# A change to a kernel

A Trainium2 kernel in raw Bass. Each change is traced through the code before it is run; then its result is given, and at the end why.

## The reference

~~~python
import numpy as np
import jax
import jax.numpy as jnp
def _softmax(x, axis=-1):
    return jax.nn.softmax(x, axis=axis)
def _gelu(x):
    return jax.nn.gelu(x, approximate=True)
def _silu(x):
    return jax.nn.silu(x)
def _sigmoid(x):
    return jax.nn.sigmoid(x)
def _layernorm(x, axis=-1, eps=1e-05):
    m = jnp.mean(x, axis=axis, keepdims=True)
    v = jnp.var(x, axis=axis, keepdims=True)
    return (x - m) / jnp.sqrt(v + eps)
def _scatter_add(tgt, idx, src, axis=0):
    return tgt.at[idx].add(src)
def _segment_sum(src, seg, n):
    return jax.ops.segment_sum(src, seg, n)
kernel_name = 'mk_seq_preln_d1_jaxref_r8_078685'
def setup_inputs(seed: int=0):
    np.random.seed(seed)
    _w = jnp.asarray
    def _L0_attn_setup():
        import jax, jax.numpy as jnp
        import numpy as np
        E = 128
        H = 16
        D = E // H
        WIN = 32
        STRIDE = 128
        G = 1
        B = 2
        L = 4097
        key = jax.random.key(seed)
        ks = jax.random.split(key, 9)
        s = 0.02
        return {'hidden_states': jax.random.normal(ks[0], (B, L, E), jnp.float32), 'Wq': jax.random.normal(ks[1], (E, E), jnp.float32) * s, 'bq': jnp.zeros((E,), jnp.float32), 'Wk': jax.random.normal(ks[2], (E, E), jnp.float32) * s, 'bk': jnp.zeros((E,), jnp.float32), 'Wv': jax.random.normal(ks[3], (E, E), jnp.float32) * s, 'bv': jnp.zeros((E,), jnp.float32), 'Wo': jax.random.normal(ks[4], (E, E), jnp.float32) * s, 'bo': jnp.zeros((E,), jnp.float32)}
    _L0_attn_in = _L0_attn_setup()
    def _L0_ffn_setup():
        import jax, jax.numpy as jnp
        import numpy as np
        NUM_EXPERTS = 8
        TOP_K = 2
        key = jax.random.key(seed)
        ks = jax.random.split(key, 5)
        B, L, E, H, N = (2, 256, 128, 256, NUM_EXPERTS)
        return {'x': jax.random.normal(ks[0], (B, L, E), dtype=jnp.float32), 'gate_kernel': jax.random.normal(ks[1], (E, N), dtype=jnp.float32) / np.sqrt(E), 'w0_kernel': jax.random.normal(ks[2], (N, E, H), dtype=jnp.float32) / np.sqrt(E), 'w1_kernel': jax.random.normal(ks[3], (N, E, H), dtype=jnp.float32) / np.sqrt(E), 'wo_kernel': jax.random.normal(ks[4], (N, H, E), dtype=jnp.float32) / np.sqrt(H)}
    _L0_ffn_in = _L0_ffn_setup()
    _d = {'L0_attn_hidden_states': _L0_attn_in['hidden_states'], 'L0_attn_Wq': _L0_attn_in['Wq'], 'L0_attn_bq': _L0_attn_in['bq'], 'L0_attn_Wk': _L0_attn_in['Wk'], 'L0_attn_bk': _L0_attn_in['bk'], 'L0_attn_Wv': _L0_attn_in['Wv'], 'L0_attn_bv': _L0_attn_in['bv'], 'L0_attn_Wo': _L0_attn_in['Wo'], 'L0_attn_bo': _L0_attn_in['bo'], 'L0_ffn_gate_kernel': _L0_ffn_in['gate_kernel'], 'L0_ffn_w0_kernel': _L0_ffn_in['w0_kernel'], 'L0_ffn_w1_kernel': _L0_ffn_in['w1_kernel'], 'L0_ffn_wo_kernel': _L0_ffn_in['wo_kernel']}
    _x0 = _d['L0_attn_hidden_states']
    _d['L0_attn_hidden_states'] = jax.random.normal(jax.random.fold_in(jax.random.key(seed), 1), (32, 256, 128), dtype=_x0.dtype)
    del _x0
    return _d
def reference(L0_attn_hidden_states, L0_attn_Wq, L0_attn_bq, L0_attn_Wk, L0_attn_bk, L0_attn_Wv, L0_attn_bv, L0_attn_Wo, L0_attn_bo, L0_ffn_gate_kernel, L0_ffn_w0_kernel, L0_ffn_w1_kernel, L0_ffn_wo_kernel):
    def _L0_attn_ref(hidden_states, Wq, bq, Wk, bk, Wv, bv, Wo, bo):
        import jax, jax.numpy as jnp
        import numpy as np
        E = 128
        H = 16
        D = E // H
        WIN = 32
        STRIDE = 128
        G = 1
        B = 2
        L = 4097
        b, seq_len, e = hidden_states.shape
        scale = 1.0 / jnp.sqrt(jnp.asarray(D, hidden_states.dtype))
        q = (hidden_states @ Wq + bq).reshape(b, seq_len, H, D)
        k = (hidden_states @ Wk + bk).reshape(b, seq_len, H, D)
        v = (hidden_states @ Wv + bv).reshape(b, seq_len, H, D)
        qg = q[:, :G]
        gw = jnp.einsum('bghd,bshd->bhgs', qg, k) * scale
        gp = jax.nn.softmax(gw, axis=-1)
        gctx = jnp.einsum('bhgs,bshd->bghd', gp, v).reshape(b, G, e)
        ql, kl, vl = (q[:, G:], k[:, G:], v[:, G:])
        Lc = seq_len - G
        num_windows = max(1, (Lc - WIN) // STRIDE + 1)
        starts = jnp.arange(num_windows) * STRIDE
        widx = starts[:, None] + jnp.arange(WIN)
        qw = ql[:, widx]
        kw = kl[:, widx]
        vw = vl[:, widx]
        aw = jnp.einsum('bwqhd,bwkhd->bwhqk', qw, kw) * scale
        ap = jax.nn.softmax(aw, axis=-1)
        ctx = jnp.einsum('bwhqk,bwkhd->bwqhd', ap, vw)
        ctx = ctx.reshape(b, num_windows * WIN, e)
        flat = widx.reshape(-1)
        local = jnp.zeros((b, Lc, e), hidden_states.dtype).at[:, flat].add(ctx)
        counts = jnp.zeros((Lc,), hidden_states.dtype).at[flat].add(1.0)
        counts = jnp.maximum(counts, 1.0)
        local = local / counts[None, :, None]
        out = jnp.concatenate([gctx, local], axis=1)
        return out @ Wo + bo
    def _L0_ffn_ref(x, gate_kernel, w0_kernel, w1_kernel, wo_kernel):
        import jax, jax.numpy as jnp
        import numpy as np
        NUM_EXPERTS = 8
        TOP_K = 2
        B, L, E = x.shape
        gate_logits = jnp.einsum('ble,en->bln', x, gate_kernel)
        top_k_weights, top_k_indices = jax.lax.top_k(gate_logits, TOP_K)
        softmax_probs = jax.nn.softmax(top_k_weights.astype(jnp.float32), axis=-1)
        weights = jnp.zeros_like(gate_logits)
        b_idx = jnp.arange(B)[:, None, None]
        l_idx = jnp.arange(L)[:, None]
        weights = weights.at[b_idx, l_idx, top_k_indices].set(softmax_probs)
        layer_w0 = jnp.einsum('ble,neh->blnh', x, w0_kernel)
        layer_w1 = jnp.einsum('ble,neh->blnh', x, w1_kernel)
        layer_mult = jax.nn.silu(layer_w0) * layer_w1
        intermediate = jnp.einsum('blnh,nhe->blne', layer_mult, wo_kernel)
        output = jnp.einsum('blne,bln->ble', intermediate, weights)
        return output
    x = L0_attn_hidden_states
    x = x + _L0_attn_ref(_layernorm(x, axis=-1), L0_attn_Wq, L0_attn_bq, L0_attn_Wk, L0_attn_bk, L0_attn_Wv, L0_attn_bv, L0_attn_Wo, L0_attn_bo)
    x = x + _L0_ffn_ref(_layernorm(x, axis=-1), L0_ffn_gate_kernel, L0_ffn_w0_kernel, L0_ffn_w1_kernel, L0_ffn_wo_kernel)
    return x
_drawn_inputs = setup_inputs
def setup_inputs(seed=0):
    import zlib
    import numpy as np
    out = dict(_drawn_inputs(seed))
    spreads = {'L0_attn_bq': (0.0, 0.8),
     'L0_attn_bk': (0.0, 0.8),
     'L0_attn_bv': (0.0, 0.317),
     'L0_attn_bo': (0.0, 0.1)}
    factors = {'L0_attn_Wq': 8.0, 'L0_attn_Wk': 8.0, 'L0_attn_Wv': 3.586}
    for name, (base, spread) in spreads.items():
        noise = np.random.default_rng([zlib.crc32(name.encode()), seed]).standard_normal(out[name].shape)
        drawn = base * np.exp(spread * noise) if base else spread * noise
        out[name] = jnp.asarray(drawn.astype(out[name].dtype))
    for name, factor in factors.items():
        out[name] = (out[name] * factor).astype(out[name].dtype)
    return out
~~~

## The kernel

This version passes the check below. Parts that the changes do not touch are left out, as marked.

~~~python
import concourse.bass as bass
from concourse import mybir
from contextlib import ExitStack
def preln_attention_moe_kernel(
    nc: bass.Bass,
    x: bass.AP,
    wq: bass.AP,
    bq: bass.AP,
    wk: bass.AP,
    bk: bass.AP,
    wv: bass.AP,
    bv: bass.AP,
# ... lines 13 to 19 left out
):
# ... lines 21 to 23 left out
    u32 = mybir.dt.uint32
    i32 = mybir.dt.int32
    ALU = mybir.AluOpType
    ACT = mybir.ActivationFunctionType
    AX = mybir.AxisListType
    NSEQ, SEQ, E = x.shape
    NE, _, H = w0.shape
# ... lines 31 to 33 left out
    P = 128
    NB = 4
    TOK = NB * P
    NTOK = NSEQ * SEQ
    NT = NTOK // TOK
    NC = NTOK // P
    NS = TOK // SEQ
    HC = H // P
    HG = HEADS // 4
# ... lines 43 to 64 stand in the diff
            return ctx.enter_context(nc.sbuf_tensor(name, shape, dt))
        def pb(name, shape, dt=fp32):
            return ctx.enter_context(nc.psum_tensor(name, shape, dt))
        def sem(name):
            return ctx.enter_context(nc.semaphore(name))
        ident = sb("ident", [P, P])
# ... lines 71 to 74 left out
        ones_row = sb("ones_row", [1, P])
        ones_b, before_b = sb("ones_b", [P, P], bf16), sb("before_b", [P, P], bf16)
        before = sb("before", [SEG, SEG])
        count_i, count_f = sb("count_i", [P, POS], i32), sb("count_f", [P, POS])
        part_i, part_f = sb("part_i", [P, 1], i32), sb("part_f", [P, 1])
# ... lines 80 to 83 left out
        G = sb("G", [P, NE])
# ... lines 85 to 87 left out
        XP = sb("XP", [P, NC, ROW])
# ... lines 89 to 99 left out
        U = sb("U", [P, NS * GR])
# ... lines 101 to 106 left out
        ws, wp, wpT = (sb(n, [P, TOK]) for n in ("ws", "wp", "wpT"))
        den_rec = sb("den_rec", [P, NB * WIN])
        C = sb("C", [P, NB, P])
# ... lines 110 to 136 stand in the diff
            sem(n) for n in ("pool_consts", "ident_ready", "masks_ready", "dve_consts"))
        wkT_done, wkT_ready, bias_done, bias_ready = (sem(n) for n in ("wkT_done", "wkT_ready", "bias_done", "bias_ready"))
        w_hi_ready, w_lo_ready = sem("w_hi_ready"), sem("w_lo_ready")
        (stats1_ready, scale1_ready, xn1_ready, T1_done, xT_ready, QK_done, q_first_ready, qk_ready,
         V_done, v_heads_ready, q_glob_ready, U_done, U_ready) = (
            sem(n) for n in ("stats1_ready", "scale1_ready", "xn1_ready", "T1_done", "xT_ready", "QK_done",
                             "q_first_ready", "qk_ready", "V_done", "v_heads_ready", "q_glob_ready", "U_done", "U_ready"))
        (S_done, G_done, ws_ready, gshift_ready, wp_ready, pg_ready, wpT_ready, diag_ready, PGT_done, pgT_ready,
         CT_done, C_ready, mix_done, gmix_ready, Z_done, zctx_ready, O_done, x1_ready) = (
            sem(n) for n in ("S_done", "G_done", "ws_ready", "gshift_ready", "wp_ready", "pg_ready", "wpT_ready",
                             "diag_ready", "PGT_done", "pgT_ready", "CT_done", "C_ready", "mix_done", "gmix_ready",
                             "Z_done", "zctx_ready", "O_done", "x1_ready"))
        stats2_ready, scale2_ready, xn2_ready, T2_done, x2T_ready, LG_done, top_ready = (
# ... lines 150 to 159 stand in the diff
                             "hT_ready", "Y_done", "y_ready"))
        def need(eng, s, n):
            if n > 0:
                eng.wait_ge(s, n)
        def has(t):
            return 0 <= t < NT
        def tile_rows(t, c, n):
            return XP[:, t * NB:(t + 1) * NB, c:c + n]
        def batch_at(s):
            for m, tiles in enumerate(BATCHES):
                if tiles[-1] + 2 == s:
                    return m
# ... lines 172 to 177 stand in the diff
        def _(sp):
# ... lines 179 to 193 stand in the diff
            for to, src in ((Bq, bq), (Bk, bk), (Bv, bv)):
                sp.dma_start(to[:], src.rearrange("(p o) -> p o", o=1)).then_inc(small_in, 16)
            sp.dma_start(bias_rows[1:2, :], bo.rearrange("(o e) -> o e", o=1)).then_inc(small_in, 16)
# ... lines 197 to 215 stand in the diff
            def scale1(t):
                pool.wait_ge(stats1_ready, t + 1)
                need(pool, xn1_ready, t)
                g.tensor_tensor(var1[:], mv1[:, :, 1], eps[:], ALU.add)
# ... lines 220 to 224 left out
                g.tensor_scalar(shift1[:], mr1[:], -1.0, None, ALU.mult).then_inc(scale1_ready, 1)
# ... lines 226 to 231 left out
            def spread_q_first(t):
                pool.wait_ge(q_first_ready, t + 1)
                need(pool, G_done, t)
                g.tensor_tensor(q_glob[:], q_first[:].unsqueeze(2).broadcast_to([P, NS, GR]),
# ... lines 236 to 251 stand in the diff
            g.memset(head_mask[:], 1.0)
# ... lines 253 to 255 left out
            g.affine_select(out=ident[:], in_=ident[:], compare_op=ALU.not_equal, fill=1.0, base=0,
# ... lines 257 to 290 left out
            g.affine_select(out=before_b[:], in_=before_b[:], compare_op=ALU.is_ge, fill=0.0, base=-1,
                            pattern=[[1, P]], channel_multiplier=-1)
            g.affine_select(out=before[:], in_=before[:], compare_op=ALU.is_ge, fill=0.0, base=-1,
                            pattern=[[1, SEG]], channel_multiplier=-1)
# ... lines 295 to 304 stand in the diff
                    scale2(s - 2)
                for _n in range(min(2, len(pending))):
                    scatter(*pending.pop(0))
# ... lines 308 to 316 left out
                if m is not None:
                    c0, n = chunks_of(m)
# ... lines 319 to 325 stand in the diff
            s_ = nc.scalar
            def normalise1(t):
                act.wait_ge(scale1_ready, t + 1)
                need(act, mix_done, t - 1)
                for j in range(NB):
                    last = s_.activation(xn1[:, t % 2, j], XP[:, t * NB + j, X1:X1 + E], ACT.Identity,
                                         scale=rstd1[:, j:j + 1], bias=shift1[:, j:j + 1])
                last.then_inc(xn1_ready, 1)
# ... lines 334 to 371 left out
            def keep_mix(t):
                act.wait_ge(mix_done, t + 1)
                need(act, Z_done, t)
                s_.activation(gmix[:], F[:, 5, 0:NS * GR], ACT.Identity).then_inc(gmix_ready, 1)
            def keep_x2T(t):
                act.wait_ge(T2_done, t + 1)
                need(act, LG_done, t)
                s_.activation(x2T[:], F[:, 6], ACT.Identity).then_inc(x2T_ready, 1)
            def tanh(m):
                n = chunks_of(m)[1]
                act.wait_ge(sgap_ready, m + 1)
# ... lines 383 to 406 stand in the diff
            normalise1(0)
            act.wait_ge(wkT_done, 1)
            s_.activation(WkT[:], F[:, 5, 0:P], ACT.Identity).then_inc(wkT_ready, 1)
            act.wait_ge(bias_done, 1)
            s_.activation(bias_rows[0:1, :], F[0:1, 6, 0:E], ACT.Identity).then_inc(bias_ready, 1)
            act.wait_ge(masks_ready, 1)
            for s in range(STEPS):
# ... lines 414 to 427 left out
                if 2 <= s < 2 + NE:
# ... lines 429 to 432 left out
                if has(s + 1):
# ... lines 434 to 448 stand in the diff
            def statistics(t, stats, mv, ready):
                for j in range(NB):
                    v.bn_stats(stats[:, j], XP[:, t * NB + j, X1:X1 + E])
                dve.drain()
                for j in range(NB):
                    last = v.bn_aggr(mv[:, j], stats[:, j])
                last.then_inc(ready, 1)
# ... lines 456 to 519 left out
            def top_two(t, c):
# ... lines 521 to 524 left out
                for j in range(NB):
                    last = v.max_index(top_no[:, c + j], top[:, c + j], F[:, 6, j * NE:(j + 1) * NE])
                last.then_inc(top_ready, 1)
            def classes(m):
                n = chunks_of(m)[1]
                need(dve, rank_done, m)
                dve.drain()
                v.tensor_copy(top_nof[:, 0:n], top_no[:, 0:n, 0:2])
# ... lines 533 to 636 stand in the diff
            for s in range(STEPS):
# ... lines 638 to 661 left out
                if has(s - 1):
# ... lines 663 to 677 stand in the diff
            def turn_x1(t):
                pe.wait_ge(xn1_ready, t + 1)
                need(pe, qk_ready, t)
                for j in range(NB):
                    last = nc.tensor.transpose(F[:, 0, j * P:(j + 1) * P], xn1[:, t % 2, j], ident[:])
                last.then_inc(T1_done, 1)
# ... lines 684 to 756 left out
            def turn_x2(t):
# ... lines 758 to 761 left out
                for j in range(NB):
                    last = nc.tensor.transpose(F[:, 6, j * P:(j + 1) * P], XP[:, t * NB + j, XN:XN + E], ident[:])
                last.then_inc(T2_done, 1)
            def score_experts(t):
                pe.wait_ge(x2T_ready, t + 1)
                for j in range(NB):
                    last = mm(F[:, 6, j * NE:(j + 1) * NE], x2T[:, j * P:(j + 1) * P], G[:], start=True, stop=True)
                last.then_inc(LG_done, 1)
            def rank_tokens(m):
                n = chunks_of(m)[1]
                pe.wait_ge(onehot_ready, m + 1)
                need(pe, dst_ready, m)
                need(pe, base_ready, m)
# ... lines 775 to 835 stand in the diff
            pe.wait_ge(small_in, 9 * 16)
# ... lines 837 to 842 stand in the diff
                    score_global(s - 1)
# ... lines 844 to 862 left out
                    rank_tokens(m)
# ... lines 864 to 880 stand in the diff
    import numpy as _np
# ... lines 882 to 895 left out
~~~

## The check

Each version is built for the chip and then run in the instruction-level simulator with its race detector on. The run must end, and the outputs must be finite and agree with the reference within bounds. A version can fail by a data race, a semaphore race, a deadlock, NaN or inf, wrong values, a read of memory that it has not written, or a refusal by the build. The simulator fills memory that was never written with NaN and refuses most reads of bytes that still belong to an earlier tile.

## Change 1, to the kernel above

~~~diff
--- before.py
+++ after.py
@@ -43,22 +43,27 @@
     QC = WIN + 1
     GR = 32
     ROUND = 12582912.0
-    NK = NE * (NE - 1) // 2
+    WH, NO, XN, WL, TO, X1 = 0, 1, 2, 2 + E, 3 + E, 4 + E
+    ROW = X1 + E
+    NK = 2 * NE
     SEG = 2 * NK
-    XN, X1, WL, WH, NO, ROW = 0, E, 2 * E, 2 * E + 1, 2 * E + 2, 2 * E + 4
     BPC = NC + 1
     CROWS = BPC * P
-    DUMMY = NK * BPC
+    DUMMY = NE * BPC
     NROWS = (DUMMY + 1) * P
-    MAXB = (NTOK + NK * (P - 1)) // P
+    MAXB = (NTOK + (NE - 1) * (P - 1)) // P
+    FULL = (NTOK - (NE - 1) * (P - 1)) // P
     POS = 96
-    FULL = NC - (NK - 1)
-    RING = 8
+    RING = 12
+    AHEAD = 4
+    NUP = 3
     BATCHES = [(2 * i, 2 * i + 1) for i in range(NT // 2 - 1)] + [(NT - 2,), (NT - 1,)]
     MAXC = 2 * NB
     x_v = x.rearrange("s l e -> (s l) e").rearrange("(t j p) e -> t p j e", j=NB, p=P)
     out_rows = out.rearrange("s l e -> (s l) e")
-    rows = nc.dram_tensor("class_rows", (NROWS, ROW), fp32).ap()
+    rows = [nc.dram_tensor("low_rows", (NROWS, ROW - XN), fp32).ap(),
+            nc.dram_tensor("high_rows", (NROWS, WL), fp32).ap()]
+    partial_rows = nc.dram_tensor("partial_rows", (NROWS, E), fp32).ap()
     ctx = ExitStack()
     with ctx:
         def sb(name, shape, dt=fp32):
@@ -110,27 +115,30 @@
         x2T = sb("x2T", [P, TOK])
         top, top_no = sb("top", [P, MAXC, 8]), sb("top_no", [P, MAXC, 8], u32)
         top_nof = sb("top_nof", [P, MAXC, 2])
-        low, high, tri, cls = (sb(n, [P, MAXC]) for n in ("low", "high", "tri", "cls"))
+        pair = sb("pair", [P, MAXC, 2])
         turned, gap, signed_gap, tanh_gap = (sb(n, [P, MAXC]) for n in ("turned", "gap", "signed_gap", "tanh_gap"))
         onehot = sb("onehot", [P, MAXC, NK], bf16)
-        picked, rank = sb("picked", [P, MAXC, NK]), sb("rank", [P, MAXC])
-        base = sb("base", [P, 2, NK])
+        picked, place = sb("picked", [P, MAXC, 2, NE]), sb("place", [P, MAXC, 2])
+        first_place = sb("first_place", [P, 2, NE])
+        base = sb("base", [P, 2, 2, NE])
         dst = sb("dst", [P, NC], u32)
         pad_rows = sb("pad_rows", [P, ROW])
         seg_col = sb("seg_col", [P, 16])
-        vals = sb("vals", [P, 4])
+        same_role = sb("same_role", [SEG, 2])
+        vals = sb("vals", [SEG, 2, 3])
         Z = sb("Z", [SEG, 2, POS])
         pad_at = sb("pad_at", [SEG, 1], i32)
-        table_f = sb("table_f", [POS, 4])
-        block_row = sb("block_row", [POS, 1], i32)
-        block_experts = sb("block_experts", [POS, 2], i32)
+        table_f = sb("table_f", [POS, 2, 3])
+        block_row_f = sb("block_row_f", [POS, 2])
+        block_row = sb("block_row", [POS, 2], i32)
+        block_expert = sb("block_expert", [POS, 2], i32)
         xg = sb("xg", [P, RING, ROW])
-        x_hi, x_lo = sb("x_hi", [P, 2, P], fp32r), sb("x_lo", [P, 2, P], fp32r)
-        sil, hid = sb("sil", [P, 2, 2, H]), sb("hid", [P, 2, 2, H])
-        hT = sb("hT", [P, 2, 2 * H])
+        x_hi, x_lo = sb("x_hi", [P, NUP, P], fp32r), sb("x_lo", [P, NUP, P], fp32r)
+        sil, hid = sb("sil", [P, NUP, H]), sb("hid", [P, NUP, H])
+        hT = sb("hT", [P, 2, H])
         y_out = sb("y_out", [P, RING, E])
         F = pb("F", [P, 8, TOK])
-        UP = F[:, 0:4]
+        UP, HT, XT, Y = F[:, 0:NUP], F[:, 3:5], F[:, 5:7], F[:, 7]
         x_in = [sem(f"x_in{t}") for t in range(NT)]
         small_in, moe_in = sem("small_in"), sem("moe_in")
         pool_consts, ident_ready, masks_ready, dve_consts = (
@@ -150,10 +158,11 @@
             sem(n) for n in ("stats2_ready", "scale2_ready", "xn2_ready", "T2_done", "x2T_ready", "LG_done", "top_ready"))
         onehot_ready, sgap_ready, tanh_ready, rank_done, dst_ready, base_ready = (
             sem(n) for n in ("onehot_ready", "sgap_ready", "tanh_ready", "rank_done", "dst_ready", "base_ready"))
-        scattered, dummy_in, pads_in = sem("scattered"), sem("dummy_in"), sem("pads_in")
+        scattered, dummy_in, pads_in = sem("scattered"), sem("dummy_in"), [sem("pads_in0"), sem("pads_in1")]
         cnt_done, n_ready, cum_done, Z_ready, table_done, table_ready = (
             sem(n) for n in ("cnt_done", "n_ready", "cum_done", "Z_ready", "table_done", "table_ready"))
         xg_in = [sem(f"xg_in{q}") for q in range(RING)]
+        partial_in = [sem(f"partial_in{q}") for q in range(RING)]
         stored = [sem(f"stored{q}") for q in range(RING)]
         XT_done, x_hi_ready, x_lo_ready, UP_done, sil_ready, hid_ready, HT_done, hT_ready, Y_done, y_ready = (
             sem(n) for n in ("XT_done", "x_hi_ready", "x_lo_ready", "UP_done", "sil_ready", "hid_ready", "HT_done",
@@ -172,6 +181,9 @@
             return None
         def chunks_of(m):
             return BATCHES[m][0] * NB, len(BATCHES[m]) * NB
+        def block_of(b):
+            return b // MAXB, b % MAXB
+        NBLK = 2 * MAXB
         STEPS = NT + 2
         block = ctx.enter_context(nc.Block())
         @block.sync
@@ -179,15 +191,27 @@
             def load_x(t):
                 sp.dma_start(tile_rows(t, X1, E), x_v[t]).then_inc(x_in[t], 16)
             def load_block(b):
-                q = b % RING
+                q, (r, i) = b % RING, block_of(b)
                 need(sp, stored[q], b // RING * 16)
-                if b == FULL:
-                    sp.wait_ge(pads_in, NK * 16)
-                row = sp.value_load(block_row[b:b + 1, 0:1], min_val=0, max_val=DUMMY * P)
-                sp.dma_start(xg[:, q], rows[bass.ds(row, P)]).then_inc(xg_in[q], 16)
-            def pad_class(c):
-                row = sp.value_load(pad_at[c:c + 1, 0:1], min_val=0, max_val=DUMMY * P)
-                sp.dma_start(rows[bass.ds(row, P)], pad_rows[:]).then_inc(pads_in, 16)
+                if i == FULL:
+                    sp.wait_ge(pads_in[r], NE * 16 * (r + 1))
+                row = sp.value_load(block_row[i:i + 1, r:r + 1], min_val=0, max_val=DUMMY * P)
+                to = xg[:, q, XN:ROW] if r == 0 else xg[:, q, 0:WL]
+                sp.dma_start(to, rows[r][bass.ds(row, P)]).then_inc(xg_in[q], 16)
+                return row
+            def load_partial(b, row):
+                q, (r, i) = b % RING, block_of(b)
+                if i == 0:
+                    for p in range(RING):
+                        sp.wait_ge(stored[p], ((MAXB - 1 - p) // RING + 1) * 16)
+                sp.dma_start(xg[:, q, X1:ROW], partial_rows[bass.ds(row, P)]).then_inc(partial_in[q], 16)
+            def pad_class(r, e):
+                p = r * NK + e
+                row = sp.value_load(pad_at[p:p + 1, 0:1], min_val=0, max_val=DUMMY * P)
+                src = pad_rows[:, XN:ROW] if r == 0 else pad_rows[:, 0:WL]
+                sp.dma_start(rows[r][bass.ds(row, P)], src).then_inc(pads_in[r], 16)
+                if r == 1:
+                    sp.dma_start(partial_rows[bass.ds(row, P)], pad_rows[:, X1:ROW]).then_inc(pads_in[r], 16)
             load_x(0)
             for to, src in ((Wq, wq), (Wk, wk), (Wv, wv), (Wo, wo), (G, gate)):
                 sp.dma_start(to[:], src).then_inc(small_in, 16)
@@ -197,19 +221,23 @@
             for t in range(1, NT):
                 load_x(t)
             sp.wait_ge(pool_consts, 1)
-            sp.dma_start(rows[DUMMY * P:(DUMMY + 1) * P], pad_rows[:]).then_inc(dummy_in, 16)
-            sp.wait_ge(dummy_in, 16)
+            sp.dma_start(rows[0][DUMMY * P:NROWS], pad_rows[:, XN:ROW]).then_inc(dummy_in, 16)
+            sp.dma_start(rows[1][DUMMY * P:NROWS], pad_rows[:, 0:WL]).then_inc(dummy_in, 16)
+            sp.dma_start(partial_rows[DUMMY * P:NROWS], pad_rows[:, X1:ROW]).then_inc(dummy_in, 16)
+            sp.wait_ge(dummy_in, 3 * 16)
             sp.wait_ge(table_ready, 1)
-            sp.wait_ge(scattered, NC * 16)
-            c = 0
-            for b in range(MAXB):
-                load_block(b)
-                if b >= RING // 2 and c < NK:
-                    pad_class(c)
-                    pad_class(c + 1)
-                    c += 2
+            sp.wait_ge(scattered, 2 * NC * 16)
+            at = {}
+            for b in range(NBLK + AHEAD):
+                if b < NBLK:
+                    at[b] = load_block(b)
+                if b >= MAXB + AHEAD:
+                    load_partial(b - AHEAD, at[b - AHEAD])
+                if AHEAD <= b < AHEAD + NE:
+                    pad_class(0, b - AHEAD)
+                    pad_class(1, b - AHEAD)
             for q in range(RING):
-                sp.wait_ge(stored[q], ((MAXB - 1 - q) // RING + 1) * 16)
+                sp.wait_ge(stored[q], ((NBLK - 1 - q) // RING + 1) * 16)
         @block.gpsimd
         def _(pool):
             g = nc.gpsimd
@@ -236,16 +264,19 @@
                                 head_mask[:].unsqueeze(1).broadcast_to([P, NS, GR]), ALU.mult).then_inc(q_glob_ready, 1)
             def scatter(m, c):
                 pool.wait_ge(dst_ready, m + 1)
-                g.indirect_dma_start(rows, bass.IndirectOffsetOnAxis(ap=dst[:, c:c + 1], axis=0), XP[:, c], None,
+                g.indirect_dma_start(rows[0], bass.IndirectOffsetOnAxis(ap=dst[:, c:c + 1], axis=0), XP[:, c, XN:ROW], None,
                                      bounds_check=NROWS - 1, oob_is_err=False).then_inc(scattered, 16)
+                g.indirect_dma_start(rows[1], bass.IndirectOffsetOnAxis(ap=XP[:, c, TO:TO + 1].bitcast(u32), axis=0),
+                                     XP[:, c, 0:WL], None, bounds_check=NROWS - 1, oob_is_err=False).then_inc(scattered, 16)
             def rest_weights(n):
                 pool.wait_ge(w_hi_ready, n + 1)
                 g.tensor_tensor(W01[:, n, 1], W_in[:, n], W01[:, n, 0], ALU.subtract).then_inc(w_lo_ready, 1)
             def store_block(b):
-                q = b % RING
+                q, (r, i) = b % RING, block_of(b)
                 pool.wait_ge(y_ready, b + 1)
-                g.indirect_dma_start(out_rows, bass.IndirectOffsetOnAxis(ap=xg[:, q, NO:NO + 1].bitcast(u32), axis=0),
-                                     y_out[:, q], None, bounds_check=NTOK - 1, oob_is_err=False).then_inc(stored[q], 16)
+                to, col, last = (partial_rows, TO, NROWS - 1) if r == 0 else (out_rows, NO, NTOK - 1)
+                g.indirect_dma_start(to, bass.IndirectOffsetOnAxis(ap=xg[:, q, col:col + 1].bitcast(u32), axis=0),
+                                     y_out[:, q], None, bounds_check=last, oob_is_err=False).then_inc(stored[q], 16)
             g.memset(half_power[:], -0.5)
             g.memset(eps[:], EPS)
             g.memset(ident[:], 0.0)
@@ -295,10 +326,10 @@
             g.iota(count_i[:], pattern=[[1, POS]], base=0, channel_multiplier=0)
             g.iota(part_i[:], pattern=[[0, 1]], base=0, channel_multiplier=1)
             g.iota(XP[:].bitcast(i32)[:, :, NO], pattern=[[P, NC]], base=0, channel_multiplier=1)
-            g.memset(XP[:, :, NO + 1], 0.0)
             g.memset(pad_rows[:], 0.0)
             pool.drain()
-            g.memset(pad_rows[:].bitcast(u32)[:, NO:NO + 1], NTOK).then_inc(pool_consts, 1)
+            g.memset(pad_rows[:].bitcast(u32)[:, NO:NO + 1], NTOK)
+            g.memset(pad_rows[:].bitcast(u32)[:, TO:TO + 1], NROWS).then_inc(pool_consts, 1)
             pending = []
             for s in range(STEPS):
                 if has(s - 2):
@@ -319,7 +350,7 @@
                     pending += [(m, c) for c in range(c0, c0 + n)]
             for m, c in pending:
                 scatter(m, c)
-            for b in range(MAXB):
+            for b in range(NBLK):
                 store_block(b)
         @block.scalar
         def _(act):
@@ -383,24 +414,24 @@
                 s_.activation(tanh_gap[:, 0:n], signed_gap[:, 0:n], ACT.Tanh).then_inc(tanh_ready, 1)
             def keep_base(m):
                 act.wait_ge(dst_ready, m + 1)
-                s_.activation(base[:], F[:, 7, TOK - NK:TOK].unsqueeze(1).broadcast_to([P, 2, NK]),
-                              ACT.Identity).then_inc(base_ready, 1)
+                total = F[:, 7, TOK - NK:TOK].rearrange("p (r e) -> p r e", e=NE)
+                s_.activation(base[:], total.unsqueeze(2).broadcast_to([P, 2, 2, NE]), ACT.Identity).then_inc(base_ready, 1)
             def split_weights(n):
                 if n == 0:
                     act.wait_ge(moe_in, 3 * 16)
                 s_.activation(W01[:, n, 0], W_in[:, n], ACT.Copy).then_inc(w_hi_ready, 1)
-            def silu(b, e):
-                act.wait_ge(UP_done, 2 * b + e + 1)
-                need(act, hid_ready, 2 * b - 3 + e)
-                s_.activation(sil[:, b % 2, e], UP[:, b % 2 * 2 + e, 0:H], ACT.Silu).then_inc(sil_ready, 1)
+            def silu(b):
+                act.wait_ge(UP_done, b + 1)
+                need(act, hid_ready, b - NUP + 1)
+                s_.activation(sil[:, b % NUP], UP[:, b % NUP, 0:H], ACT.Silu).then_inc(sil_ready, 1)
             def split_x(b):
                 act.wait_ge(XT_done, b + 1)
-                need(act, UP_done, 2 * (b - 1))
-                s_.activation(x_hi[:, b % 2], F[:, 6, 0:P], ACT.Copy).then_inc(x_hi_ready, 1)
+                need(act, UP_done, b - NUP + 1)
+                s_.activation(x_hi[:, b % NUP], XT[:, b % 2, 0:P], ACT.Copy).then_inc(x_hi_ready, 1)
             def keep_hT(b):
                 act.wait_ge(HT_done, b + 1)
                 need(act, Y_done, b - 1)
-                s_.activation(hT[:, b % 2], F[:, 4 + b % 2], ACT.Copy).then_inc(hT_ready, 1)
+                s_.activation(hT[:, b % 2], HT[:, b % 2, 0:H], ACT.Copy).then_inc(hT_ready, 1)
             act.dma_start(W_in[:, :, 0:H], w0.rearrange("n e h -> e n h")).then_inc(moe_in, 16)
             act.dma_start(W_in[:, :, H:2 * H], w1.rearrange("n e h -> e n h")).then_inc(moe_in, 16)
             act.dma_start(W2[:].rearrange("p n c e -> p (n c) e"), w2.rearrange("n (c p) e -> p (n c) e", p=P)).then_inc(moe_in, 16)
@@ -434,15 +465,13 @@
                     normalise1(s + 1)
                 if m is not None:
                     keep_base(m)
-            split_x(0)
-            for b in range(MAXB + 1):
-                if b < MAXB:
-                    silu(b, 0)
-                    silu(b, 1)
-                if b + 1 < MAXB:
-                    split_x(b + 1)
-                if b >= 1:
-                    keep_hT(b - 1)
+            for b in range(-2, NBLK + 2):
+                if b >= 0 and b < NBLK:
+                    silu(b)
+                if b + 2 < NBLK:
+                    split_x(b + 2)
+                if b >= 2:
+                    keep_hT(b - 2)
         @block.vector
         def _(dve):
             v = nc.vector
@@ -533,104 +562,107 @@
                 v.tensor_tensor(gap[:, 0:n], top[:, 0:n, 0], top[:, 0:n, 1], ALU.subtract)
                 dve.drain()
                 a, b = top_nof[:, 0:n, 0], top_nof[:, 0:n, 1]
-                v.tensor_tensor(low[:, 0:n], a, b, ALU.min)
-                v.tensor_tensor(high[:, 0:n], a, b, ALU.max)
+                v.tensor_tensor(pair[:, 0:n, 0], a, b, ALU.min)
+                v.tensor_tensor(pair[:, 0:n, 1], a, b, ALU.max)
                 v.tensor_tensor(turned[:, 0:n], b, a, ALU.is_gt)
                 dve.drain()
-                v.scalar_tensor_tensor(tri[:, 0:n], high[:, 0:n], -1.0, high[:, 0:n], ALU.add, ALU.mult)
                 v.scalar_tensor_tensor(signed_gap[:, 0:n], turned[:, 0:n], -0.5, gap[:, 0:n], ALU.add, ALU.mult).then_inc(sgap_ready, 1)
-                dve.drain()
-                v.scalar_tensor_tensor(cls[:, 0:n], tri[:, 0:n], 0.5, low[:, 0:n], ALU.mult, ALU.add)
-                dve.drain()
-                v.tensor_tensor(onehot[:, 0:n], count_f[:, 0:NK].unsqueeze(1).broadcast_to([P, n, NK]),
-                                cls[:, 0:n].unsqueeze(2).broadcast_to([P, n, NK]), ALU.is_equal).then_inc(onehot_ready, 1)
+                v.tensor_tensor(onehot[:, 0:n].rearrange("p j (r e) -> p (j r) e", e=NE),
+                                count_f[:, 0:NE].unsqueeze(1).broadcast_to([P, 2 * n, NE]),
+                                pair[:, 0:n].rearrange("p j r -> p (j r)").unsqueeze(2).broadcast_to([P, 2 * n, NE]),
+                                ALU.is_equal).then_inc(onehot_ready, 1)
             def places(m):
                 c0, n = chunks_of(m)
                 dve.wait_ge(tanh_ready, m + 1)
                 v.tensor_scalar(XP[:, c0:c0 + n, WL], tanh_gap[:, 0:n], 0.5, 0.5, ALU.mult, ALU.add)
                 v.tensor_scalar(XP[:, c0:c0 + n, WH], tanh_gap[:, 0:n], -0.5, 0.5, ALU.mult, ALU.add)
                 dve.wait_ge(rank_done, m + 1)
-                v.tensor_tensor(picked[:, 0:n], F[:, 7, 0:n * NK].rearrange("p (j c) -> p j c", c=NK), onehot[:, 0:n], ALU.mult)
-                dve.drain()
-                v.tensor_reduce(rank[:, 0:n], picked[:, 0:n], AX.X, ALU.add)
-                dve.drain()
-                v.scalar_tensor_tensor(dst[:, c0:c0 + n], cls[:, 0:n], float(CROWS), rank[:, 0:n], ALU.mult, ALU.add).then_inc(dst_ready, 1)
-            (c_cls, c_part, c_full, c_t, c_hi, c_lo, c_65, c_cnt, c_fl, c_rem, c_n, c_blk, c_cum, c_end, c_a, c_b) = (
-                seg_col[:, i:i + 1] for i in range(16))
+                v.tensor_tensor(picked[:, 0:n].rearrange("p j r e -> p j (r e)"),
+                                F[:, 7, 0:n * NK].rearrange("p (j c) -> p j c", c=NK), onehot[:, 0:n], ALU.mult)
+                dve.drain()
+                v.tensor_reduce(place[:, 0:n], picked[:, 0:n], AX.X, ALU.add)
+                dve.drain()
+                v.tensor_copy(dst[:, c0:c0 + n], place[:, 0:n, 0])
+                v.tensor_copy(XP[:].bitcast(u32)[:, c0:c0 + n, TO], place[:, 0:n, 1]).then_inc(dst_ready, 1)
+            (c_role, c_q, c_part, c_full, c_e, c_first, c_cnt, c_fl, c_rem, c_n, c_blk, c_cum, c_end, c_a, c_b, c_t) = (
+                seg_col[0:SEG, i:i + 1] for i in range(16))
             def segments():
+                pf = part_f[0:SEG]
                 v.tensor_copy(count_f[:], count_i[:])
                 v.tensor_copy(part_f[:], part_i[:])
                 dve.drain()
-                v.tensor_scalar(c_part, part_f[:], float(NK), None, ALU.is_ge)
-                dve.drain()
-                v.scalar_tensor_tensor(c_cls, c_part, -float(NK), part_f[:], ALU.mult, ALU.add)
+                v.tensor_scalar(c_role, pf, float(NK), None, ALU.is_ge)
+                v.tensor_scalar(first_place[:, 0], count_f[:, 0:NE], float(CROWS), None, ALU.mult)
+                v.tensor_scalar(first_place[:, 1], count_f[:, 0:NE], float(CROWS), None, ALU.mult)
+                dve.drain()
+                v.scalar_tensor_tensor(c_q, c_role, -float(NK), pf, ALU.mult, ALU.add)
+                v.tensor_scalar(same_role[:, 0:1], c_role, -1.0, 1.0, ALU.mult, ALU.add)
+                v.tensor_copy(same_role[:, 1:2], c_role)
+                dve.drain()
+                v.tensor_scalar(c_part, c_q, float(NE), None, ALU.is_ge)
+                dve.drain()
+                v.scalar_tensor_tensor(c_e, c_part, -float(NE), c_q, ALU.mult, ALU.add)
                 v.tensor_scalar(c_full, c_part, -1.0, 1.0, ALU.mult, ALU.add)
-                v.memset(c_hi, 1.0)
-                dve.drain()
-                for h in range(2, NE):
-                    v.scalar_tensor_tensor(c_t, c_cls, float(h * (h - 1) // 2), c_hi, ALU.is_ge, ALU.add)
-                    dve.drain()
-                    v.tensor_copy(c_hi, c_t)
-                    dve.drain()
-                v.scalar_tensor_tensor(c_a, c_hi, -1.0, c_hi, ALU.add, ALU.mult)
-                dve.drain()
-                v.scalar_tensor_tensor(c_lo, c_a, -0.5, c_cls, ALU.mult, ALU.add)
-                v.tensor_scalar(c_65, c_cls, float(BPC), None, ALU.mult)
-                v.memset(vals[:, 3:4], 1.0)
-                dve.drain()
-                v.tensor_copy(vals[:, 1:2], c_lo)
-                v.tensor_copy(vals[:, 2:3], c_hi).then_inc(dve_consts, 1)
+                dve.drain()
+                v.tensor_scalar(c_first, c_e, float(BPC), None, ALU.mult)
+                v.tensor_scalar(vals[:, :, 1], same_role[:], c_e, None, ALU.mult)
+                v.tensor_copy(vals[:, :, 2], same_role[:])
+                v.tensor_scalar(before[:, 0:NK], before[:, 0:NK], same_role[:, 0:1], None, ALU.mult)
+                v.tensor_scalar(before[:, NK:SEG], before[:, NK:SEG], same_role[:, 1:2], None, ALU.mult).then_inc(dve_consts, 1)
             def queue():
-                r = slice(0, SEG)
                 dve.wait_ge(cnt_done, 1)
-                v.tensor_copy(c_cnt[r], F[r, 6, 0:1])
-                dve.drain()
-                v.tensor_scalar(c_a[r], c_cnt[r], 1.0 / P, -(P - 1) / (2.0 * P), ALU.mult, ALU.add)
-                dve.drain()
-                v.tensor_scalar(c_b[r], c_a[r], ROUND, None, ALU.add)
-                dve.drain()
-                v.tensor_scalar(c_fl[r], c_b[r], -ROUND, None, ALU.add)
-                dve.drain()
-                v.scalar_tensor_tensor(c_rem[r], c_fl[r], -float(P), c_cnt[r], ALU.mult, ALU.add)
-                v.tensor_tensor(c_t[r], c_fl[r], c_full[r], ALU.mult)
-                v.tensor_tensor(c_a[r], c_fl[r], c_part[r], ALU.mult)
-                dve.drain()
-                v.scalar_tensor_tensor(c_b[r], c_rem[r], 0.0, c_part[r], ALU.is_gt, ALU.mult)
-                v.tensor_tensor(c_blk[r], c_a[r], c_65[r], ALU.add)
-                dve.drain()
-                v.tensor_tensor(c_n[r], c_b[r], c_t[r], ALU.add).then_inc(n_ready, 1)
-                v.scalar_tensor_tensor(pad_at[:], c_65[r], float(P), c_cnt[r], ALU.mult, ALU.add)
+                v.scalar_tensor_tensor(c_cnt, c_first, -float(P), F[0:SEG, 6, 0:1], ALU.mult, ALU.add)
+                v.tensor_copy(pad_at[:], F[0:SEG, 6, 0:1])
+                dve.drain()
+                v.tensor_scalar(c_a, c_cnt, 1.0 / P, -(P - 1) / (2.0 * P), ALU.mult, ALU.add)
+                dve.drain()
+                v.tensor_scalar(c_b, c_a, ROUND, None, ALU.add)
+                dve.drain()
+                v.tensor_scalar(c_fl, c_b, -ROUND, None, ALU.add)
+                dve.drain()
+                v.scalar_tensor_tensor(c_rem, c_fl, -float(P), c_cnt, ALU.mult, ALU.add)
+                v.tensor_tensor(c_t, c_fl, c_full, ALU.mult)
+                v.tensor_tensor(c_a, c_fl, c_part, ALU.mult)
+                dve.drain()
+                v.scalar_tensor_tensor(c_b, c_rem, 0.0, c_part, ALU.is_gt, ALU.mult)
+                v.tensor_tensor(c_blk, c_a, c_first, ALU.add)
+                dve.drain()
+                v.tensor_tensor(c_n, c_b, c_t, ALU.add).then_inc(n_ready, 1)
                 dve.wait_ge(cum_done, 1)
-                v.tensor_copy(c_cum[r], F[r, 6, 1:2])
-                dve.drain()
-                v.tensor_tensor(c_end[r], c_cum[r], c_n[r], ALU.add)
-                v.tensor_scalar(Z[:, 0], count_f[r, :], c_cum[r], None, ALU.is_ge)
-                v.tensor_tensor(c_a[r], c_blk[r], c_cum[r], ALU.subtract)
-                dve.drain()
-                v.scalar_tensor_tensor(Z[:, 1], count_f[r, :], c_end[r], Z[:, 0], ALU.is_lt, ALU.mult)
-                v.tensor_scalar(vals[r, 0:1], c_a[r], -float(DUMMY), None, ALU.add).then_inc(Z_ready, 1)
+                v.tensor_copy(c_cum, F[0:SEG, 6, 1:2])
+                dve.drain()
+                v.tensor_tensor(c_end, c_cum, c_n, ALU.add)
+                v.tensor_scalar(Z[:, 0], count_f[0:SEG, :], c_cum, None, ALU.is_ge)
+                v.tensor_tensor(c_a, c_blk, c_cum, ALU.subtract)
+                dve.drain()
+                v.scalar_tensor_tensor(Z[:, 1], count_f[0:SEG, :], c_end, Z[:, 0], ALU.is_lt, ALU.mult)
+                v.tensor_scalar(c_b, c_a, -float(DUMMY), None, ALU.add)
+                dve.drain()
+                v.tensor_scalar(vals[:, :, 0], same_role[:], c_b, None, ALU.mult).then_inc(Z_ready, 1)
                 dve.wait_ge(table_done, 1)
-                v.tensor_copy(table_f[:], F[0:POS, 6, 4:8])
-                dve.drain()
-                v.scalar_tensor_tensor(c_a[0:POS], table_f[:, 3:4], part_f[0:POS], table_f[:, 0:1], ALU.mult, ALU.add)
-                v.tensor_copy(block_experts[:], table_f[:, 1:3])
-                dve.drain()
-                v.tensor_scalar(block_row[:], c_a[0:POS], float(DUMMY), float(P), ALU.add, ALU.mult).then_inc(table_ready, 1)
-            def product(b, e):
-                q = b % RING
-                if e == 0:
-                    dve.wait_ge(xg_in[q], b // RING * 16 + 16)
-                dve.wait_ge(sil_ready, 2 * b + e + 1)
-                need(dve, HT_done, b - 1)
-                v.scalar_tensor_tensor(hid[:, b % 2, e], sil[:, b % 2, e], xg[:, q, WL + e:WL + e + 1],
-                                       UP[:, b % 2 * 2 + e, H:2 * H], ALU.mult, ALU.mult).then_inc(hid_ready, 1)
+                v.tensor_copy(table_f[:], F[0:POS, 6, 8:14].rearrange("p (r c) -> p r c", c=3))
+                dve.drain()
+                v.scalar_tensor_tensor(block_row_f[:], table_f[:, :, 2], part_f[0:POS], table_f[:, :, 0], ALU.mult, ALU.add)
+                v.tensor_copy(block_expert[:], table_f[:, :, 1])
+                dve.drain()
+                v.tensor_scalar(block_row[:], block_row_f[:], float(DUMMY), float(P), ALU.add, ALU.mult).then_inc(table_ready, 1)
+            def product(b):
+                dve.wait_ge(sil_ready, b + 1)
+                need(dve, HT_done, b - NUP + 1)
+                v.tensor_tensor(hid[:, b % NUP], sil[:, b % NUP], UP[:, b % NUP, H:2 * H], ALU.mult).then_inc(hid_ready, 1)
             def rest_x(b):
                 dve.wait_ge(x_hi_ready, b + 1)
-                v.tensor_tensor(x_lo[:, b % 2], F[:, 6, 0:P], x_hi[:, b % 2], ALU.subtract).then_inc(x_lo_ready, 1)
+                v.tensor_tensor(x_lo[:, b % NUP], XT[:, b % 2, 0:P], x_hi[:, b % NUP], ALU.subtract).then_inc(x_lo_ready, 1)
             def keep_y(b):
-                q = b % RING
+                q, (r, i) = b % RING, block_of(b)
                 dve.wait_ge(Y_done, b + 1)
-                v.tensor_tensor(y_out[:, q], xg[:, q, X1:X1 + E], F[:, 7, 0:E], ALU.add).then_inc(y_ready, 1)
+                if r == 0:
+                    dve.wait_ge(xg_in[q], b // RING * 16 + 16)
+                else:
+                    dve.wait_ge(partial_in[q], (b // RING - (MAXB - 1 - q) // RING) * 16)
+                col = WL if r == 0 else WH
+                v.scalar_tensor_tensor(y_out[:, q], Y[:, 0:E], xg[:, q, col:col + 1], xg[:, q, X1:ROW],
+                                       ALU.mult, ALU.add).then_inc(y_ready, 1)
             statistics1(0)
             dve.wait_ge(pool_consts, 1)
             segments()
@@ -663,15 +695,13 @@
                     add_attention(s - 1)
                     statistics2(s - 1)
             queue()
-            rest_x(0)
-            for b in range(MAXB + 2):
-                if b < MAXB:
-                    product(b, 0)
-                    product(b, 1)
-                if b + 1 < MAXB:
-                    rest_x(b + 1)
-                if b >= 2:
-                    keep_y(b - 2)
+            for b in range(-2, NBLK + 3):
+                if b >= 0 and b < NBLK:
+                    product(b)
+                if b + 2 < NBLK:
+                    rest_x(b + 2)
+                if b >= 3:
+                    keep_y(b - 3)
         @block.tensor
         def _(pe):
             mm = nc.tensor.matmul
@@ -775,61 +805,54 @@
                 R = F[:, 7, 0:n * NK].rearrange("p (j c) -> p j c", c=NK)
                 mm(R, before_b[:], onehot[:, 0:n], start=True, stop=False)
                 for d in range(1, n):
-                    mm(R[:, d:n], ones_b[:], onehot[:, 0:n - d], start=False, stop=(d == n - 1 and m == 0))
-                if m > 0:
-                    mm(R, ones_row[:], base[0:1, 0].unsqueeze(1).broadcast_to([1, n, NK]), start=False, stop=True)
+                    mm(R[:, d:n], ones_b[:], onehot[:, 0:n - d], start=False, stop=False)
+                so_far = first_place[0:1] if m == 0 else base[0:1, :, 0]
+                so_far_j = so_far.unsqueeze(1).broadcast_to([1, n, 2, NE])
+                mm(R.rearrange("p j (r e) -> p j r e", e=NE), ones_row[:], so_far_j, start=False, stop=True)
                 total = F[:, 7, TOK - NK:TOK]
                 for j in range(n):
-                    last = mm(total, ones_b[:], onehot[:, j], start=(j == 0), stop=(j == n - 1 and m == 0))
-                if m > 0:
-                    last = mm(total, ones_row[:], base[0:1, 0], start=False, stop=True)
-                last.then_inc(rank_done, 1)
+                    mm(total, ones_b[:], onehot[:, j], start=(j == 0), stop=False)
+                mm(total.rearrange("p (r e) -> p r e", e=NE), ones_row[:], so_far, start=False, stop=True).then_inc(rank_done, 1)
             def queue():
                 pe.wait_ge(base_ready, len(BATCHES))
                 pe.wait_ge(top_ready, NT)
-                mm(F[0:SEG, 6, 0:1], base[0:1].rearrange("p r c -> p (r c)"), ones_row[:, 0:1], start=True, stop=True).then_inc(cnt_done, 1)
+                mm(F[0:SEG, 6, 0:1], base[0:1].rearrange("p r d e -> p (r d e)"), ones_row[:, 0:1], start=True, stop=True).then_inc(cnt_done, 1)
                 pe.wait_ge(n_ready, 1)
-                mm(F[0:SEG, 6, 1:2], before[:], seg_col[0:SEG, 10:11], start=True, stop=True).then_inc(cum_done, 1)
+                mm(F[0:SEG, 6, 1:2], before[:], seg_col[0:SEG, 9:10], start=True, stop=True).then_inc(cum_done, 1)
                 pe.wait_ge(Z_ready, 1)
-                mm(F[0:POS, 6, 4:8], Z[:, 1], vals[0:SEG, :], start=True, stop=True).then_inc(table_done, 1)
+                mm(F[0:POS, 6, 8:14], Z[:, 1], vals[:].rearrange("p r c -> p (r c)"), start=True, stop=True).then_inc(table_done, 1)
                 pe.wait_ge(table_ready, 1)
                 pe.wait_ge(w_lo_ready, NE)
             def turn_x(b):
                 q = b % RING
                 pe.wait_ge(xg_in[q], b // RING * 16 + 16)
-                need(pe, x_lo_ready, b)
-                nc.tensor.transpose(F[:, 6, 0:P], xg[:, q, XN:XN + E], ident[:]).then_inc(XT_done, 1)
+                need(pe, x_lo_ready, b - 1)
+                nc.tensor.transpose(XT[:, b % 2, 0:P], xg[:, q, XN:XN + E], ident[:]).then_inc(XT_done, 1)
             def up(b):
-                experts = [pe.value_load(block_experts[b:b + 1, e:e + 1], min_val=0, max_val=NE - 1) for e in range(2)]
+                r, i = block_of(b)
+                expert = pe.value_load(block_expert[i:i + 1, r:r + 1], min_val=0, max_val=NE - 1)
                 pe.wait_ge(x_lo_ready, b + 1)
-                need(pe, hid_ready, 2 * (b - 1))
+                need(pe, hid_ready, b - NUP + 1)
                 w01 = W01[:].rearrange("p n r h -> p (n r h)")
-                for e in range(2):
-                    hi = w01[:, bass.ds(experts[e] * (4 * H), 2 * H)]
-                    lo = w01[:, bass.ds(experts[e] * (4 * H) + 2 * H, 2 * H)]
-                    to = UP[:, b % 2 * 2 + e]
-                    mm(to, x_hi[:, b % 2], hi, start=True, stop=False)
-                    mm(to, x_hi[:, b % 2], lo, start=False, stop=False)
-                    mm(to, x_lo[:, b % 2], hi, start=False, stop=True).then_inc(UP_done, 1)
-                return experts
+                hi = w01[:, bass.ds(expert * (4 * H), 2 * H)]
+                lo = w01[:, bass.ds(expert * (4 * H) + 2 * H, 2 * H)]
+                mm(UP[:, b % NUP], x_hi[:, b % NUP], hi, start=True, stop=False)
+                mm(UP[:, b % NUP], x_hi[:, b % NUP], lo, start=False, stop=False)
+                mm(UP[:, b % NUP], x_lo[:, b % NUP], hi, start=False, stop=True).then_inc(UP_done, 1)
+                return expert
             def turn_h(b):
-                pe.wait_ge(hid_ready, 2 * b + 2)
+                pe.wait_ge(hid_ready, b + 1)
                 need(pe, hT_ready, b - 1)
-                for e in range(2):
-                    for c in range(HC):
-                        i = e * HC + c
-                        last = nc.tensor.transpose(F[:, 4 + b % 2, i * P:(i + 1) * P], hid[:, b % 2, e, c * P:(c + 1) * P], ident[:])
+                for c in range(HC):
+                    last = nc.tensor.transpose(HT[:, b % 2, c * P:(c + 1) * P], hid[:, b % NUP, c * P:(c + 1) * P], ident[:])
                 last.then_inc(HT_done, 1)
-            def down(b, experts):
+            def down(b, expert):
                 pe.wait_ge(hT_ready, b + 1)
                 need(pe, y_ready, b)
                 w2_ = W2[:].rearrange("p n c e -> p (n c e)")
-                for e in range(2):
-                    for c in range(HC):
-                        i = e * HC + c
-                        last = mm(F[:, 7, 0:E], hT[:, b % 2, i * P:(i + 1) * P],
-                                  w2_[:, bass.ds(experts[e] * (HC * E) + c * E, E)],
-                                  start=(i == 0), stop=(i == 2 * HC - 1))
+                for c in range(HC):
+                    last = mm(Y[:, 0:E], hT[:, b % 2, c * P:(c + 1) * P], w2_[:, bass.ds(expert * (HC * E) + c * E, E)],
+                              start=(c == 0), stop=(c == HC - 1))
                 last.then_inc(Y_done, 1)
             pe.wait_ge(ident_ready, 1)
             turn_x1(0)
@@ -837,6 +860,7 @@
             nc.tensor.transpose(F[:, 5, 0:P], Wk[:], ident[:]).then_inc(wkT_done, 1)
             mm(F[0:1, 6, 0:E], Bv[:], Wo[:], start=True, stop=True).then_inc(bias_done, 1)
             pe.wait_ge(pool_consts, 1)
+            pe.wait_ge(dve_consts, 1)
             for s in range(STEPS):
                 if has(s - 1):
                     score_windows(s - 1)
@@ -864,17 +888,18 @@
                 if has(s - 1):
                     project_out(s - 1)
             queue()
-            experts = {}
+            expert = {}
             turn_x(0)
-            for b in range(MAXB + 2):
-                if b < MAXB:
-                    experts[b] = up(b)
-                if b + 1 < MAXB:
-                    turn_x(b + 1)
-                if 1 <= b <= MAXB:
-                    turn_h(b - 1)
-                if b >= 2:
-                    down(b - 2, experts.pop(b - 2))
+            turn_x(1)
+            for b in range(NBLK + 3):
+                if b < NBLK:
+                    expert[b] = up(b)
+                if b + 2 < NBLK:
+                    turn_x(b + 2)
+                if 2 <= b < NBLK + 2:
+                    turn_h(b - 2)
+                if b >= 3:
+                    down(b - 3, expert.pop(b - 3))
 _INS = ['L0_attn_hidden_states', 'L0_attn_Wq', 'L0_attn_bq', 'L0_attn_Wk', 'L0_attn_bk', 'L0_attn_Wv', 'L0_attn_bv',
         'L0_attn_Wo', 'L0_attn_bo', 'L0_ffn_gate_kernel', 'L0_ffn_w0_kernel', 'L0_ffn_w1_kernel', 'L0_ffn_wo_kernel']
 def kernel(**inputs):
~~~

### Trace

1. Hunks in order.
- Constants: `NK` = 16, `SEG` = 32, new row layout, `MAXB`, `FULL`, `RING` = 12, `NUP` = 3; DRAM `rows[0]`, `rows[1]`, `partial_rows`.
- Buffers: `pair`, `place`, `first_place`, `base`, `same_role`, `vals`, `block_row`, `block_expert`; PSUM UP banks 0-2, HT 3-4, XT 5-6, Y 7.
- Semaphores: `pads_in` pair, `partial_in[q]`. Helpers `block_of`, `NBLK`.
- Sync: `load_block`, `load_partial`, `pad_class`, the main loop.
- Pool: two scatters per chunk, two kinds of store, a second pad memset.
- Scalar: `keep_base`, `silu`, `split_x`, `keep_hT`, the loop.
- Vector: one-hot, `places`, `segments`, `queue`, `product`, `rest_x`, `keep_y`.
- Tensor: rank with a seed, queue, three-deep pipeline, a wait on `dve_consts`.

2. Numbers. NTOK = 8192, NC = 64, BPC = 65, CROWS = 8320, DUMMY = 520, NROWS = 66688. MAXB = (8192+889)//128 = 70, NBLK = 140. FULL = 7303//128 = 57. Is 7 classes per role right with 8 experts? The low expert is 0..6 and the high one 1..7, so at most 7 classes are nonempty. At most 70 blocks occur, and blocks 0..56 are full. POS = 96 covers 70.

3. Row layout. WH 0, NO 1, XN 2..129, WL 130, TO 131, X1 132..259. `XP[:, c, XN:ROW]` is 258 columns and `rows[0]` is ROW-XN = 258. `XP[:, c, 0:WL]` is 130, as is `rows[1]`. Every column has a writer: NO by iota, TO and WL/WH by `places`, X1 and XN by the layer. The removed `NO + 1` memset leaves no hole. Omitted users of XP cannot be checked; the printed ones use the names.

4. Space. `xg` grows by 4160 bytes per partition, `y_out` 2048, x_hi/x_lo 1024; sil/hid and `hT` shrink by 4096, and the one-hot buffers shrink too. Net growth is about 2.4 KiB; the full total cannot be formed.

5. Ranks. `onehot` viewed as (j r) e compares `count_f` 0..7 with `pair`, drained beforehand. R takes `before_b`, then shifted ones, then the seed with `stop=True`. For m = 0 the seed is `first_place[0:1]`, e·8320 per role. Who orders that write? `dve_consts` is raised at the end of `segments`, after drains, and Tensor waits for it. `segments` needs only `pool_consts` after `statistics1(0)`, so no cycle arises there. The `total` group starts after R ends; its `start` clears bits in bank 7 but leaves R's data, as the Trainium skill says of PSUM `first_mm`. Closed.

6. `keep_base` writes base as (r, d, e), duplicated over d. Segment p has role p≥16, part q≥8, e = q mod 8: the same order. `c_cnt` = base − 65e·128, a plain count. The floor gives −0.496..+0.496 around the integer, so it is exact. `c_n` is the tenth name, column 9, and Tensor reads `seg_col[0:SEG, 9:10]`. `before` is masked by `same_role`, so each role's cumulative count starts at zero. Its Pool write precedes the `pool_consts` drain.

7. Table. `vals` holds (block−cum−DUMMY, e, 1) times role; output is 6 columns at 8:14. `block_row` = (pos·1 + value + 520)·128; an unmatched position gives DUMMY·P. Drains stand between `c_b` and `vals`, and `Z[:, 1]` is older than that drain. The bank 6 reads for `c_cnt` and `pad_at` precede `n_ready`. Closed.

8. Pads. The last class may end at 58240+8192 = 66432, plus 128 = 66560 = DUMMY·P: inside. `pads_in[0]` totals 8·16 = 128, `pads_in[1]` 16·16 = 256; the wait `NE * 16 * (r + 1)` is the full total each time. All are issued by b = 11, before b = 57. `dummy_in` waits for 48 of 48 and `scattered` for 2048 of 2048, so no partial completion satisfies a wait.

9. Do the pad writes to `partial_rows` race with Pool's low stores? They are unordered. Pads touch rows from a class end on, stores touch `TO` = real high places, below that end. Pad tokens carry TO = NROWS and fail `bounds_check` NROWS−1. The bytes are disjoint.

10. `load_partial(70)` at Sync's b = 74 waits for every store of blocks 0..69. Can that hang? `keep_y(69)` is in Vector's trip 72, after `rest_x(74)`; `down(69)` is in Tensor's trip 72, after `turn_x(74)`. Both need block 74 in `xg`. Sync's trip 74 runs `load_block(74)` first, needing `stored[2]` ≥ 96, i.e. block 62. So block 74 is issued and 69 completes. Later, `keep_y(b)` follows `rest_x(b+5)`, whose load needs the store of b−7 and, for block 127, also the pads of `pads_in[1]`, issued by b = 11. The last partials go out in trips 140..143. No cycle.

11. Slot reuse. `partial_in[q]` for b = 70: q = 10, 5−59//12 = 1, value 16. For b = 72: q = 0, 6−5 = 1. For b = 139: q = 7, 11−5 = 6, and the slot's high blocks 79, 91, 103, 115, 127, 139 number six. A new partial follows `load_block`'s wait on `stored[q]`, so each semaphore has one transfer in flight. In the high half Vector reads WH without waiting on `xg_in`; Y_done comes from Tensor, whose `turn_x(b)` waited on it. `y_out` reuse follows the same chain. Column WL is stale in high slots, but `keep_y` uses WH and the store NO.

12. Is `partial_rows` landed when read? All low stores are waited for at i == 0, tails by `pads_in[1]` at block 127, dummies by `dummy_in`.

13. Pipeline guards. `up(b)` needs hid of b−3, so UP[b%3] is free; `split_x(b)` needs up(b−3); `turn_x(b)` needs `x_lo_ready` ≥ b−1, i.e. rest_x(b−2), the same XT bank. `product(b)` needs turn_h(b−3), `turn_h(b)` keep_hT(b−2), `keep_hT(b)` down(b−2), `down(b)` keep_y(b−1). Each frees exactly the slot rewritten. Trip 3: product(3) needs HT_done 1, made in Tensor's trip 2; up(3) needs hid_ready 1. It moves.

14. Bank entry. XT(1) writes bank 6 after `table_ready`, when Vector has copied the table. Bank 5's attention readers precede `top_ready` NT through the chain for tile 15. Bank 7 is released by `base_ready`. Two engines share a bank only with a semaphore between them.

15. Values. Low: Y·WL + x1 goes to TO; high: Y·WH + partial goes to NO. Weight commutes with the down projection. `keep_y` has one PSUM input plus a [P,1] scalar, which is legal. The moving seed has three free dims; the Trainium skill gives a 4-D operand layout.

16. `at` keeps 140 loaded row values in Python, while Tensor pops its own. Only five are live by use. Whether the builder frees registers by use or by object lifetime is not shown, so this is a residual risk and not a finding.

17. Forecast: no fault follows from the printed lines. The riskiest access is the partial load in the high half, closed by the `sp.wait_ge(stored[p], ...)` loop and by `load_block(74)` being issued before it. A pass is expected.

Verdict before the run: it passes the check (chance of passing: 84 in 100).

### Result

The version passed the check. It also gave the right result on a Trainium2 chip.

## Why change 1 passed

A near version produced NaN or inf:

~~~text
NonfiniteError: partial_rows has 10752 nan elements, 65.625%
~~~

From that version to this one:

~~~diff
--- before.py
+++ after.py
@@ -195,5 +195,5 @@
                 need(sp, stored[q], b // RING * 16)
                 if i == FULL:
-                    sp.wait_ge(pads_in[r], NE * 16)
+                    sp.wait_ge(pads_in[r], NE * 16 * (r + 1))
                 row = sp.value_load(block_row[i:i + 1, r:r + 1], min_val=0, max_val=DUMMY * P)
                 to = xg[:, q, XN:ROW] if r == 0 else xg[:, q, 0:WL]
@@ -211,4 +211,6 @@
                 src = pad_rows[:, XN:ROW] if r == 0 else pad_rows[:, 0:WL]
                 sp.dma_start(rows[r][bass.ds(row, P)], src).then_inc(pads_in[r], 16)
+                if r == 1:
+                    sp.dma_start(partial_rows[bass.ds(row, P)], pad_rows[:, X1:ROW]).then_inc(pads_in[r], 16)
             load_x(0)
             for to, src in ((Wq, wq), (Wk, wk), (Wv, wv), (Wo, wo), (G, gate)):
@@ -222,5 +224,6 @@
             sp.dma_start(rows[0][DUMMY * P:NROWS], pad_rows[:, XN:ROW]).then_inc(dummy_in, 16)
             sp.dma_start(rows[1][DUMMY * P:NROWS], pad_rows[:, 0:WL]).then_inc(dummy_in, 16)
-            sp.wait_ge(dummy_in, 32)
+            sp.dma_start(partial_rows[DUMMY * P:NROWS], pad_rows[:, X1:ROW]).then_inc(dummy_in, 16)
+            sp.wait_ge(dummy_in, 3 * 16)
             sp.wait_ge(table_ready, 1)
             sp.wait_ge(scattered, 2 * NC * 16)
~~~

The weak spot is `partial_rows`. `load_partial` reads 128 whole rows of it, but `store_block` for a low block writes only the rows named by real tokens' `TO`. Pad tokens carry `NROWS`, which `bounds_check` drops. The rows past a high class's end are therefore written only by `sp.dma_start(partial_rows[bass.ds(row, P)], pad_rows[:, X1:ROW])`, and the dummy block only by the third `dummy_in` transfer. `NE * 16 * (r + 1)` = 256 covers both transfers of each high `pad_class`, and `load_block(127)` waits for it before any tail partial is loaded.

The near version had none of this. A block of `partial_rows` has 128 · 128 = 16384 elements. 10752 of them is 84 rows, 65.625%. So 44 rows of the block had been stored and 84 had not. That is the tail block of a high class, since a dummy block would be wholly unwritten. The dummy fill is thus needed by the code, but this message does not show it.

The deciding rule, that never-written memory holds NaN, comes from the statement of the check; the message agrees. Low stores are ordered before the reads by the `stored[p]` loop at `i == 0`, because the Trainium skill makes the full completion count the only proof that data has landed. The version also gave the right result on a chip.

The trace in hindsight. The forecast was right. Steps 9 and 12 decided it: step 9 shows that the pad rows and the stored rows are disjoint and that pad tokens' stores are dropped, and step 12 names the three writers of `partial_rows` with their waits. Step 8 gives the count of 256. Recounting 70, 57, 66688, the 66560 limit, `stored[2]` ≥ 96 for block 74 and the six partials of slot 7 agrees with the code. Step 14's claim about bank 5 rests on left-out attention lines, and step 4 formed no total. The result settles the space doubt of step 4 and the row values kept in `at` of step 16.

To carry over. When a change adds a DRAM buffer filled by an indexed scatter that drops some rows and read back in whole blocks, find a writer and a full-count wait for every row that a partly filled or dummy block reads.
